# A change to a kernel

A Trainium2 kernel in raw Bass. Each change is traced through the code before it is run; then its result is given, and at the end why.

## The inputs

From the reference program:

~~~python
kernel_name = 'mk_hybrid_d1_jaxref_r8_b96e72'
~~~

The reference program's inputs, by name, type and shape:

~~~text
L0_attn_a_input_data: float32 [16, 256, 128]
L0_attn_a_qk: float32 [128, 128]
L0_attn_a_ov: float32 [128, 128]
L0_attn_b_ln1_g: float32 [128]
L0_attn_b_ln1_b: float32 [128]
L0_attn_b_w_in: float32 [128, 512]
L0_attn_b_w_conv: float32 [256, 4]
L0_attn_b_b_conv: float32 [256]
L0_attn_b_w_xproj: float32 [256, 96]
L0_attn_b_w_dt: float32 [64, 256]
L0_attn_b_b_dt: float32 [256]
L0_attn_b_A_log: float32 [256, 16]
L0_attn_b_Dp: float32 [256]
L0_attn_b_w_out: float32 [256, 128]
L0_attn_b_ln2_g: float32 [128]
L0_attn_b_ln2_b: float32 [128]
L0_attn_b_w_ff1: float32 [128, 512]
L0_attn_b_b_ff1: float32 [512]
L0_attn_b_w_ff2: float32 [512, 128]
L0_attn_b_b_ff2: float32 [128]
L0_ffn_Wg: float32 [128, 8]
L0_ffn_W1: float32 [8, 128, 256]
L0_ffn_W2: float32 [8, 256, 128]
~~~

## The kernel

This version passes the check below. Parts that the changes do not touch are left out, as marked.

~~~python
from contextlib import ExitStack
import concourse.bass as bass
from concourse import mybir
P = 128
ALU = mybir.AluOpType
ACT = mybir.ActivationFunctionType
# ... lines 7 to 12 stand in the diff
DIGITS = 15
class Chain:
    def __init__(self, eng, sem):
        self.eng, self.sem = eng, sem
        self.base, self.i, self.per, self.trips, self.k = 0, None, 0, 0, 0
    def loop(self, i, per, trips):
        self.base += self.k
        self.i, self.per, self.trips, self.k = i, per, trips, 0
    def end(self):
        assert self.k == self.per, (self.k, self.per)
        self.base += self.per * self.trips
        self.i, self.k = None, 0
    def step(self, ins):
        ins.then_inc(self.sem, 1)
        self.k += 1
    def wait(self):
        at = self.base + self.k
        self.eng.wait_ge(self.sem, at if self.i is None else self.i * self.per + at)
    def link(self, ins):
        self.step(ins)
        self.wait()
def hybrid_kernel(nc, x_in, qk, ov, ln1_g, ln1_b, w_in, w_conv, b_conv, w_xproj, w_dt, b_dt, A_log, Dp, w_out,
                  ln2_g, ln2_b, w_ff1, b_ff1, w_ff2, b_ff2, Wg, W1, W2, out, normed_rows, routed_out):
    B, S, D = x_in.shape
    T = B * S
    NT = T // P
    E = Wg.shape[1]
    F = W1.shape[2]
    FC = F // P
    CAP = max(1, T // E)
    RT = NT + E - 1
    TURNS = -(-NT // 3)
    DI, TAPS = w_conv.shape
    NB = DI // P
# ... lines 47 to 50 left out
    G = 512
    NG = T // G
# ... lines 53 to 57 left out
    R8 = 8
# ... lines 59 to 61 left out
    with ExitStack() as ctx:
        def sb(name, shape, dt=F32):
            return ctx.enter_context(nc.sbuf_tensor(name, shape, dt))
# ... lines 65 to 67 left out
        bank = [y_ps[:, k, :] for k in range(2)]
# ... lines 69 to 71 left out
        bank = [b[:, :] for b in bank]
        X = sb("X", [P, NT, D])
        r_delta = sb("r_delta", [P, NB, T])
        r_du = sb("r_du", [P, NB, T])
        r_xm = sb("r_xm", [P, NB, T])
        r_zs = sb("r_zs", [P, NB, T])
        delta, du, xm, zs = r_delta, r_du, r_xm, r_zs
        W1s = r_du[:, 0, 0:E * F].rearrange("p (e f) -> p e f", e=E)
# ... lines 80 to 90 stand in the diff
        mask, qk_s, ov_s = early[:, 0:S], early[:, S:S + D], early[:, S + D:S + 2 * D]
        wconv_row = early[0:1, 512:512 + TAPS * DI].rearrange("p (k c) -> p k c", k=TAPS)
        kcmp = early[:, 1536:1536 + RT * (E - 1)].rearrange("p (k e) -> p k e", e=E - 1)
        ktab = early[:, 1856:1856 + RT]
# ... lines 95 to 100 left out
        def carve(at, *shape):
            n = 1
            for k in shape:
                n *= k
            names = " ".join("abcd"[:len(shape)])
            v = work[:, at:at + n]
            if len(shape) > 1:
                v = v.rearrange(f"p ({names}) -> p {names}", **dict(zip("abcd", shape)))
            return v
# ... lines 110 to 125 left out
        fC = carve(3072, E, NT)
        incl = carve(3328, E, NT)
# ... lines 128 to 131 left out
        key_high = carve(4096, 2, P).bitcast(I32)
        key_low = carve(3072, 2, P).bitcast(I32)
        key_scaled = carve(3328, 2, P)
        key_rest = carve(2816, 2, P)
        thr_row = carve(4352, P)
        reached = carve(4480, 3, 2, P)
# ... lines 138 to 148 stand in the diff
        proj = carve(0, 2, G)
        pos_part = [carve(4096, NB, G), carve(2048, NB, G)]
        ln_part = [carve(5120, NB, G), carve(3072, NB, G)]
        xaT = carve(2048, B, SP_)
# ... lines 153 to 159 left out
        not_before_b = sb("not_before_b", [P, P], BF16)
        flag_b = sb("flag_b", [P, E, NT], BF16)
        cnt_b = sb("cnt_b", [P, E], BF16)
        resets = sb("resets", [P, E, NT])
# ... lines 164 to 171 stand in the diff
        to_signs = sb("to_signs", [P, 3], BF16)
        digits = sb("digits", [P, 3])
        below = sb("below", [P, 3])
        least = sb("least", [P, 1])
        base = sb("base", [P, 3])
        high = sb("high", [P, 1])
        high_i = sb("high_i", [P, 1], I32)
        low_i = sb("low_i", [P, 1], I32)
        cand = sb("cand", [P, 3])
        n_below = sb("n_below", [P, 3], BF16)
# ... lines 182 to 189 stand in the diff
        stats = sb("stats", [P, NT, 6])
        mean2 = sb("mean2", [P, NT])
        var4 = sb("var4", [P, NT])
# ... lines 193 to 206 left out
        dBuT = [wfold, dBuT1]
        duT = sb("duT", [P, 2, GT - 1, DI])
        C_bc2 = sb("C_bc2", [P, 2, G])
# ... lines 210 to 217 stand in the diff
        wdt_s = sb("wdt_s", [R, DI])
        bdt_s = sb("bdt_s", [P, NB])
        Aneg = sb("Aneg", [P, NB, N])
# ... lines 221 to 262 left out
        shifted, exps, kept = sem("f_shifted"), sem("f_exps"), sem("f_kept")
        hot_tile_made, source_ps, source_made = sem("f_hot_tile"), sem("f_source_ps"), sem("f_source")
        class Ffn:
            def __init__(self, l):
# ... lines 267 to 278 left out
                self.routed = sem(f"f{l}_routed")
                self.kept = kept
                self.hot_tile = hot_tile_made
                self.tile_ids = sem(f"f{l}_tile_ids")
                self.hot_place = sem(f"f{l}_hot_place")
                self.source_ps = source_ps
                self.source = source_made
# ... lines 286 to 344 left out
        def col(v, axis=1):
            return v.unsqueeze(axis)
        def over_tiles(v):
            return col(v, 2).broadcast_to([P, E, NT])
        def over_experts(v):
            return col(v, 1).broadcast_to([P, E, NT])
        def by_tile(v):
            return v.rearrange("p e j -> p j e")
        c_rows = routed_out[0:N * T // D, :].rearrange("(n a) d -> n (a d)", n=N)
        STEPS = NG * N
        def tokens_of(g):
            return slice(g * G, (g + 1) * G)
        def rows(routed, i):
            return routed[bass.ds(i * (3 * P), 3 * P), :].rearrange("(k p) d -> p k d", p=P)
# ... lines 359 to 376 left out
        BEHIND = 3
# ... lines 378 to 385 left out
        COUNT_BANK = (3, 1)
# ... lines 387 to 389 left out
        def _(sp):
# ... lines 391 to 395 left out
            sp.dma_start(wg_rows, Wg.rearrange("(a d) e -> a (d e)", a=1).broadcast_to([P, D * E])).then_inc(
# ... lines 397 to 405 left out
            with nc.allow_non_contiguous_dma(reason="small weights"):
# ... lines 407 to 421 left out
                ld(bff2_s, b_ff2.rearrange("(a d) -> a d", a=1).broadcast_to([3, D]))
            def keep_normed(f):
                sp.wait_ge(f.turn.xs, 1)
                sp.dma_start(normed_rows.rearrange("(j p) d -> p j d", p=P), XN).then_inc(f.kept, 16)
# ... lines 426 to 439 left out
            for m in range(STEPS):
# ... lines 441 to 443 left out
                sp.dma_start(C_bc[m % 3], c_rows[n:n + 1, tokens_of(g)].broadcast_to([P, G])).then_inc(s_C[m % 3], 16)
# ... lines 445 to 457 left out
        @block.gpsimd
        def _(pool):
            ch = Chain(pool, g_chain)
# ... lines 461 to 467 stand in the diff
            ch.link(pool.memset(mask[:, :], 0.0))
            ch.step(pool.affine_select(out=ident[:, :], in_=ident[:, :], compare_op=ALU.not_equal, fill=1.0, base=0,
                                       pattern=[[-1, P]], channel_multiplier=1))
            ch.link(pool.affine_select(out=mask[:, P:S], in_=mask[:, P:S], compare_op=ALU.is_ge, fill=MASKED, base=0,
                                       pattern=[[-1, P]], channel_multiplier=1))
# ... lines 473 to 480 stand in the diff
            ch.step(pool.iota(em8[:, :, :], [[1, E], [0, NT]], base=-E, channel_multiplier=0,
                              allow_small_or_imprecise_dtypes=True))
# ... lines 483 to 491 stand in the diff
                              allow_small_or_imprecise_dtypes=True))
            ch.step(pool.memset(to_signs[:, 0:2], 0.0))
            ch.step(pool.memset(to_signs[:, 2:3], float(CAP // P)))
            ch.link(pool.iota(kk[:, :, :], [[1, RT], [-1, E]], base=-1, channel_multiplier=0,
                              allow_small_or_imprecise_dtypes=True))
            ch.step(pool.iota(kk[:, :, E - 1], [[-1, RT]], base=RT - 1, channel_multiplier=0,
                              allow_small_or_imprecise_dtypes=True))
            ch.step(pool.affine_select(out=not_before_b[:, :], in_=not_before_b[:, :], compare_op=ALU.is_ge,
                                       fill=0.0, base=0, pattern=[[-1, P]], channel_multiplier=1))
            ch.step(pool.memset(resets[:, :, 0:1], 0.0))
            pairs = NT // 2
            blocks = same_expert[:, :].rearrange("p (e j) -> p e j", j=pairs)
            ch.step(pool.affine_select(out=blocks, in_=blocks, compare_op=ALU.is_ge, fill=0.0, base=0,
                                       pattern=[[-pairs, P // pairs], [0, pairs]], channel_multiplier=1))
            ch.wait()
            ch.step(pool.affine_select(out=blocks, in_=blocks, compare_op=ALU.is_ge, fill=0.0, base=pairs - 1,
                                       pattern=[[pairs, P // pairs], [0, pairs]], channel_multiplier=-1))
# ... lines 509 to 511 left out
            half = D * E // 2
            while half >= E:
                ch.link(pool.tensor_tensor(wg_rows[:, 0:half], wg_rows[:, 0:half], wg_rows[:, half:2 * half], ALU.add))
                half //= 2
            ch.link(pool.tensor_scalar(wg_rows[:, 0:E], wg_rows[:, 0:E], -1.0 / D, None, ALU.mult))
            pool.tensor_tensor(Wg_s[:, 0:E], Wg_s[:, 0:E], wg_rows[:, 0:E], ALU.add).then_inc(s_wide, 1)
            def routed(f):
                pool.wait_ge(f.source, f.n)
                pool.wait_ge(f.kept, 16 * f.n)
                for i in range(TURNS):
                    if i > 1:
                        pool.wait_ge(f.x_ps, i - 1)
                    for s in range(min(3, NT - i * 3)):
                        k = i * 3 + s
                        pool.indirect_dma_start(out=xin[:, i % 2, s, :], out_offset=None, in_=normed_rows,
                                                in_offset=bass.IndirectOffsetOnAxis(ap=source[:, k:k + 1],
                                                                                    axis=0)).then_inc(f.loaded[i % 2], 16)
                pool.wait_ge(f.stored, 16 * (RT // 3 + 1))
                for j in range(NT):
                    pool.indirect_dma_start(out=Y[:, j, :], out_offset=None, in_=routed_out,
                                            in_offset=bass.IndirectOffsetOnAxis(ap=pos[:, j:j + 1],
                                                                                axis=0)).then_inc(
                                                gathered[j // GT], 16)
            routed(ffn[0])
# ... lines 536 to 544 left out
            for m in range(STEPS):
                pool.wait_ge(c_h, m + 1)
                pool.wait_ge(s_C[m % 3], 16 * (m // 3 + 1))
                pool.tensor_tensor(h[:, m % 4], h[:, m % 4], col(C_bc[m % 3]).broadcast_to([P, NB, G]),
# ... lines 549 to 558 left out
            routed(ffn[1])
        @block.scalar
        def _(act):
            ch = Chain(act, a_chain)
            A = nc.scalar.activation
            act.preload_act_table(ACT.Exp)
            def attend(n, c=0):
# ... lines 566 to 568 left out
                if has(-1):
                    act.wait_ge(a_pT_ps, n + c)
                    A(pT_a[:, 1 - s], bank[1][:, 0:384], ACT.Copy).then_inc(a_pT, 1)
                if has(0):
                    act.wait_ge(a_max, (n * 2) + (2 * c + 2))
                    A(pr_a[:, s, 0:P], sc_a[:, s, 0:P], ACT.Exp, scale=-1.0, bias=nmax[:, s, 0:1],
                      accum_out=psum_e[:, s, 0:1])
                    A(pr_a[:, s, P:P + S], sc_a[:, s, P:P + S], ACT.Exp, scale=-1.0, bias=nmax[:, s, 1:2],
                      accum_out=psum_e[:, s, 1:2]).then_inc(a_exp, 1)
                if has(1):
                    act.wait_ge(a_uv_ps, n + (c + 2))
                    A(uv_a[:, 1 - s, 0:S], bank[3 - s][:, 0:S], ACT.Copy).then_inc(a_uv, 1)
                    if has(-1):
                        act.wait_ge(a_out_ps, n + c)
                    A(uv_a[:, 1 - s, S:2 * S], bank[3 - s][:, S:2 * S], ACT.Copy)
# ... lines 584 to 588 left out
            def tokens_turned(g):
                act.wait_ge(ffn[0].turn.ps, g + 1)
                A(xsT_t[g % 2], bank[TOKEN_BANK[g % 2]], ACT.Copy).then_inc(ffn[0].turn.xT, 1)
            def kept_logits(g):
                f = ffn[0]
                act.wait_ge(f.logits, g + 1)
                A(logits_s[:, :, g * GT:(g + 1) * GT],
                  bank[LOGIT_BANK][:, 0:GT * WIDE].rearrange("p (q w) -> p w q", w=WIDE)[:, 0:E, :],
                  ACT.Copy).then_inc(f.logits_s, 1)
# ... lines 598 to 609 left out
            def route_ffn(f):
                act.wait_ge(f.shifted, f.n)
                A(pe, pe, ACT.Exp).then_inc(f.exps, 1)
                def normed(start, n):
                    for j in range(start, min(start + n, NT)):
                        last = A(XN[:, j, :], X[:, j, :], ACT.Identity, scale=rs[:, j:j + 1], bias=nmr[:, j:j + 1])
# ... lines 616 to 619 left out
                A(key_scaled, key_high, ACT.Copy, scale=float(1 << LOW)).then_inc(f.signs, 1)
                for k in range(DIGITS):
                    act.wait_ge(f.tried, tries_made(k))
                    with nc.allow_low_precision(reason="even sums up to 256 are exact"):
# ... lines 624 to 631 stand in the diff
                        act.wait_ge(f.h_ps, i * 3 + (s + 1))
                        A(rhT[:, s], bank[s][:, 0:F], ACT.Gelu).then_inc(f.h, 1)
                with act.Fori(0, RT // 3) as i:
                    tiles(i)
            route_ffn(ffn[0])
            act.wait_ge(s_weights, 16 * (N_WEIGHTS - 1))
            ch.link(A(Aneg[:, :, :], Aneg[:, :, :], ACT.Exp))
            ch.link(A(Aneg[:, :, :], Aneg[:, :, :], ACT.Copy, scale=-1.0))
            act.preload_act_table(ACT.Silu)
            def second_block(g):
                act.wait_ge(m_conv, g + 1 + max(0, g - UNFOLDED))
                A(xm[:, 1, g * G:(g + 1) * G], conv_sum[:, g % 2], ACT.Silu, bias=bconv_s[:, 1:2]).then_inc(m_x1, 1)
                if g >= UNFOLDED:
                    act.wait_ge(m_conv, g + 2 + g - UNFOLDED)
                    A(xm[:, 0, tokens_of(g)], xm[:, 0, tokens_of(g)], ACT.Silu, bias=bconv_s[:, 0:1]).then_inc(m_xc, 1)
            def turned_group(g):
                act.wait_ge(m_turn.ps, g + 1)
                A(xaT[:, g * GB:(g + 1) * GB, PAD:SP_], bank[0].rearrange("p (q t) -> p q t", q=GB), ACT.Identity,
                  scale=g1[:, 0:1], bias=b1[:, 0:1]).then_inc(m_turn.xT, 1)
            def mixer_rows(g):
# ... lines 652 to 654 left out
                for q in range(GT):
                    j = g * GT + q
                    last = A(xs[:, g % 2, q, :], X[:, j, :], ACT.Identity, scale=rs2[:, j:j + 1],
# ... lines 658 to 663 left out
            for g in range(NG):
                at = slice(g * G, (g + 1) * G)
                if g < UNFOLDED:
                    turned_group(g + 1)
                    act.wait_ge(m_xc_ps, g + 1)
                    A(xm[:, 0, at], bank[2], ACT.Silu, bias=bconv_s[:, 0:1]).then_inc(m_xc, 1)
# ... lines 670 to 672 left out
                A(conv_sum[:, g % 2], bank[X1_BANK[g % 2]], ACT.Copy, scale=wconv_s[:, 1, PAD:TAPS]).then_inc(m_taps, 1)
                if g >= UNFOLDED:
                    act.wait_ge(m_xc_ps, g + 1)
                    A(xm[:, 0, at], bank[X0_BANK[g]], ACT.Copy, scale=wconv_s[:, 0, PAD:TAPS]).then_inc(m_taps, 1)
# ... lines 677 to 679 left out
                for b in range(NB):
                    last = A(zs[:, b, at], bank[4 + b], ACT.Silu)
# ... lines 682 to 686 left out
            def folded(g):
# ... lines 688 to 691 left out
                A(ln_part[s][:, 1], bank[5 + 2 * s], ACT.Abs, bias=bdt_s[:, 1:2]).then_inc(m_abs, 1)
                ch.step(A(ln_part[s][:, 0], bank[4 + 2 * s], ACT.Abs, bias=bdt_s[:, 0:1]))
                A(pos_part[s][:, 0], bank[4 + 2 * s], ACT.Relu, bias=bdt_s[:, 0:1]).then_inc(m_raw, 1)
            def softened(g):
# ... lines 696 to 698 left out
                ch.link(A(ln_part[s], ln_part[s], ACT.Exp, scale=-1.0))
                A(ln_part[s], ln_part[s], ACT.Ln, bias=one_c[:, 0:1]).then_inc(m_soft, 1)
            def turned_du(g, pair):
                act.wait_ge(c_uT_ps, g * 2 + (pair + 1))
                if pair == 0:
                    A(duT[:, g % 2, 0:2], bank[3].rearrange("p (k d) -> p k d", k=2), ACT.Copy).then_inc(c_uT, 1)
                else:
                    A(duT[:, g % 2, 2], bank[3][:, 0:DI], ACT.Copy)
                    if g > 1:
                        act.wait_ge(c_dBu, (g - 1) * N)
                    A(dBuT[g % 2][:, GT - 1, :], bank[3][:, DI:2 * DI], ACT.Copy).then_inc(c_uT, 1)
            def turned_y(g):
# ... lines 711 to 713 left out
                A(yT[g], y_ps[:, :, :].rearrange("p a (k d) -> p (a k) d", d=DI), ACT.Copy).then_inc(c_yT, 1)
            def scaled(m):
# ... lines 716 to 720 left out
                for k in range(GT - 2 if n in POOL_TURNS + DVE_TURNS else GT - 1):
                    last = A(dBuT[m % 2][:, k, :], duT[:, g % 2, k], ACT.Copy, scale=B_T[:, g * GT + k, n:n + 1])
# ... lines 723 to 727 left out
            def decayed(m):
# ... lines 729 to 733 left out
                for b in range(NB):
                    d = delta[:, b, tokens_of(g)].rearrange("p (q t) -> p q t", q=GB)[:, :, 1:S]
                    o = decay[:, m % 2, b, :].rearrange("p (q t) -> p q t", q=GB)[:, :, 1:S]
                    last = A(o, d, ACT.Exp, scale=Aneg[:, b, n:n + 1])
# ... lines 738 to 765 left out
            def mixed_rows(g):
                act.wait_ge(d_factors, g + 1)
                for q in range(GT):
                    at = slot(g, 0) + q
                    last = A(xs_d[:, q, :], XA[:, g * GT + q, :], ACT.Identity, scale=rs2[:, at:at + 1],
                             bias=nmr2[:, at:at + 1])
                last.then_inc(d_turn.xs, 1)
            def mixed_turned(g):
                act.wait_ge(d_turn.ps, g + 1)
                A(xsT_d, bank[5], ACT.Identity, scale=g2[:, 0:1], bias=b2[:, 0:1]).then_inc(d_turn.xT, 1)
            def hidden(g):
                for c in range(FFC):
                    act.wait_ge(d_h_ps, g * FFC + (c + 1))
                    A(hT[:, c], bank[HIDDEN_BANK[c]], ACT.Gelu_apprx_tanh, bias=bff1_s[:, c:c + 1]).then_inc(d_h, 1)
            def tokens_turned(g):
                act.wait_ge(f.turn.ps, g + 1)
                A(xsT[:, 1], bank[OUT_BANK], ACT.Copy).then_inc(f.turn.xT, 1)
            def kept(g):
                act.wait_ge(f.logits, g + 1)
                A(logits_s[:, :, g * GT:(g + 1) * GT],
                  bank[3][:, 0:GT * WIDE].rearrange("p (q w) -> p w q", w=WIDE)[:, 0:E, :],
                  ACT.Copy).then_inc(f.logits_s, 1)
# ... lines 788 to 805 left out
        def _(dve):
            V = nc.vector
            ch = Chain(dve, v_chain)
            def norm_factors(at=slice(0, NT), n=NT, kinds=slice(0, 1)):
                st, k = stats[:, at, :], kinds.stop - kinds.start
                mean, var = mean2[:, at], var4[:, at]
                v, t, r, o = vv[:, 0:k, at], t32[:, 0:k, at], factor[:, kinds, at], offset[:, kinds, at]
                ch.step(V.tensor_tensor(mean, st[:, :, 1], st[:, :, 4], ALU.add))
                ch.step(V.tensor_tensor(var, st[:, :, 1], st[:, :, 4], ALU.subtract))
# ... lines 815 to 821 left out
                ch.link(V.tensor_scalar(r.bitcast(I32), v.bitcast(I32), 1, None, ALU.logical_shift_right))
                ch.link(V.tensor_scalar(r.bitcast(I32), r.bitcast(I32), -1.0, float(0x5f3759df), ALU.mult, ALU.add))
# ... lines 824 to 827 left out
                ch.link(V.scalar_tensor_tensor(out=o, in0=col(mean).broadcast_to([P, k, n]), scalar=-0.5,
# ... lines 829 to 841 left out
            norm_factors(slice(0, NT // 4), NT // 4)
# ... lines 843 to 880 left out
            norm_factors(slice(NT // 4, NT), NT * 3 // 4)
# ... lines 882 to 889 left out
            norm_factors(slice(0, NT), NT)
            dve.wait_ge(s_const, 1)
            def route_ffn(f, n):
                logits = logits_s
                dve.wait_ge(f.logits_s, NG)
                ch.link(V.tensor_reduce(tl, by_tile(logits), AX, ALU.max))
                ch.link(V.tensor_tensor(pe, logits, over_experts(tl), ALU.subtract))
                V.tensor_tensor(pe, pe, over_experts(rs), ALU.mult).then_inc(f.shifted, 1)
                dve.wait_ge(f.exps, f.n)
                ch.link(V.tensor_reduce(tl, by_tile(pe), AX, ALU.add))
                ch.link(V.reciprocal(tl, tl))
                V.tensor_tensor(prob, pe, over_experts(tl), ALU.mult).then_inc(f.to_turn, 1)
                def first_tries(k):
                    V.tensor_scalar(cand[:, :], digits[:, :], float(4 ** (k - 1)), -0.5, ALU.mult,
# ... lines 904 to 906 left out
                turned = bank[4][:, 0:2 * P].rearrange("p (h t) -> p h t", h=2).bitcast(I32)
                V.tensor_scalar(key_high, turned, LOW, None, ALU.logical_shift_right).then_inc(f.tried, 1)
                ch.step(V.tensor_scalar(key_low, turned, (1 << LOW) - 1, None, ALU.bitwise_and))
                def three(v):
                    return v.broadcast_to([P, 3])
                for k in range(DIGITS):
                    unit = float(4 ** ((HIGH_DIGITS if k < HIGH_DIGITS else DIGITS) - 1 - k))
                    keys = key_high if k < HIGH_DIGITS else key_rest
                    dve.wait_ge(f.tried, tries_made(k))
                    with nc.allow_low_precision(reason="counts up to 256 are exact"):
# ... lines 917 to 920 left out
                    if unit > 1:
                        ch.step(V.scalar_tensor_tensor(out=base[:, :], in0=below[:, :], scalar=unit / 4,
# ... lines 923 to 926 left out
                    ch.link(V.tensor_scalar(enough[:, :], bank[COUNT_BANK[k % 2]][:, 0:3], T - CAP + 0.5, 0.0,
                                            ALU.is_le, ALU.add, accum_out=digit[:, :]))
                    if unit > 1:
                        V.scalar_tensor_tensor(out=cand[:, :], in0=three(digit[:, :]), scalar=unit,
                                               in1=base[:, :], op0=ALU.mult, op1=ALU.add).then_inc(f.tried, 1)
                    elif k < HIGH_DIGITS:
                        first_tries(DIGITS - HIGH_DIGITS)
                        ch.link(V.tensor_scalar(high[:, :], digit[:, :], least[:, :], float(1 << LOW), ALU.add,
                                                ALU.mult))
                        dve.wait_ge(f.signs, 1)
                        V.scalar_tensor_tensor(out=key_rest, in0=key_scaled, scalar=high[:, :], in1=key_low,
                                               op0=ALU.subtract, op1=ALU.add).then_inc(f.tried, 1)
# ... lines 939 to 941 left out
                V.tensor_tensor(thr_row.bitcast(I32), low_i[:, :].broadcast_to([P, P]),
                                high_i[:, :].broadcast_to([P, P]), ALU.bitwise_or).then_inc(f.to_turn, 1)
                dve.wait_ge(f.turned, 2)
                thr = over_tiles(bank[4][:, 0:P].rearrange("p (e j) -> p e j", e=E)[:, :, 0])
                equal = flag_b[:, :, :]
                V.tensor_tensor(equal, prob, thr, ALU.is_equal).then_inc(f.flags, 1)
                ch.link(V.tensor_tensor(above, prob, thr, ALU.is_gt))
# ... lines 949 to 961 stand in the diff
                                               op1=ALU.mult))
                ch.link(V.tensor_tensor(sel, first, above, ALU.add))
                with nc.allow_low_precision(reason="whole numbers"):
                    ch.link(V.tensor_reduce(tl_b, by_tile(sel), AX, ALU.max))
                ch.link(V.tensor_tensor(sel, sel, over_experts(tl_b), ALU.subtract))
                ch.link(V.scalar_tensor_tensor(out=fA, in0=sel, scalar=2.0, in1=prob, op0=ALU.mult, op1=ALU.add))
                ch.link(V.tensor_reduce(gate[:, :], by_tile(fA), AX, ALU.max))
                ch.link(V.tensor_tensor(fB, fA, over_experts(gate[:, :]), ALU.is_equal))
                ch.link(V.tensor_tensor(fB, fB, em8[:, :, :], ALU.mult))
                with nc.allow_low_precision(reason="whole numbers"):
                    ch.link(V.tensor_reduce(tl_b, by_tile(fB), AX, ALU.min))
# ... lines 973 to 1009 stand in the diff
                ch.link(V.tensor_tensor(ktab[:, :], ktab[:, :], kk[:, :, E - 1], ALU.min))
                three = ktab[:, :].rearrange("p (i s) -> p i s", s=3)
                ch.link(V.scalar_tensor_tensor(out=three[:, :, 1], in0=three[:, :, 2], scalar=float(E),
                                               in1=three[:, :, 1], op0=ALU.mult, op1=ALU.add))
                V.scalar_tensor_tensor(out=etab[:, :], in0=three[:, :, 1], scalar=float(E), in1=three[:, :, 0],
# ... lines 1015 to 1022 stand in the diff
                    if not first:
                        dve.wait_ge(f.h_ps, i * 3)
                    for s in range(3):
# ... lines 1026 to 1054 left out
            V.tensor_tensor(wfold[:, :, 0:P], col(win_s[:, 0:P]).broadcast_to([P, TAPS, P]),
# ... lines 1056 to 1063 left out
            ch.link(V.tensor_tensor(bff2_rest, bff2_s, bff2_hi, ALU.subtract))
# ... lines 1065 to 1067 left out
            ch.link(V.tensor_tensor(bff2_low, bff2_rest, bff2_mid, ALU.subtract))
# ... lines 1069 to 1075 left out
            def factors(g, n):
                norm_factors(slice(g * GT, (g + n) * GT), n * GT, slice(0, 2))
# ... lines 1078 to 1125 left out
            def soft(g):
                at = tokens_of(g)
                dve.wait_ge(m_relu, g + 1)
                dve.wait_ge(m_soft, g + 1)
                V.tensor_tensor(delta[:, :, at], pos_part[g % 2], ln_part[g % 2], ALU.add).then_inc(m_delta, 1)
                dve.wait_ge(m_delta, g + 1)
                V.tensor_tensor(du[:, :, at], delta[:, :, at], xm[:, :, at], ALU.mult).then_inc(m_du, 1)
# ... lines 1133 to 1142 left out
            def scaled_last(pair):
# ... lines 1144 to 1146 left out
                V.tensor_tensor(diagB[:, pair % 2], col(bank[2][:, 0:P]).broadcast_to([P, 2, P]),
                                col(B_T[:, g * GT + GT - 1, n:n + 2], 2).broadcast_to([P, 2, P]),
# ... lines 1149 to 1203 left out
            def factors_of(i):
# ... lines 1205 to 1211 left out
                if i >= BEHIND:
                    at, tiles = slot(i, 1), slice((i - BEHIND) * GT, (i - BEHIND + 1) * GT)
# ... lines 1214 to 1245 left out
        def _(pe_):
            mm, tr = nc.tensor.matmul, nc.tensor.transpose
# ... lines 1248 to 1256 left out
            def weighted(n, c=0):
# ... lines 1258 to 1261 left out
                mm(bank[6 + r][:, 0:P], pT_a[:, r, 0:P], v[0], start=True, stop=True)
                mm(bank[6 + r][:, P:S], pT_a[:, r, P:2 * P], v[0], start=True, stop=False)
                mm(bank[6 + r][:, P:S], pT_a[:, r, 2 * P:3 * P], v[1], start=False, stop=True).then_inc(a_out_ps, 1)
            def attend(n, c=0):
# ... lines 1266 to 1276 left out
                if has(0):
                    pe_.wait_ge(a_uv, n + (c + 1))
                    mm(bank[4 + s][:, 0:P], uv_a[:, s, 0:P], xT_a[:, s, 0:P], start=True, stop=True)
                    mm(bank[4 + s][:, P:P + S], uv_a[:, s, P:S], xT_a[:, s, :], start=True,
# ... lines 1281 to 1283 left out
                if has(1):
                    pe_.wait_ge(a_xT, n + (c + 2))
                    mm(bank[2 + r][:, 0:S], qk_s[:, :], xT_a[:, r], start=True, stop=True)
                    for k in range(2):
                        last = mm(bank[2 + r][:, S + k * P:S + (k + 1) * P], xT_a[:, r, k * P:(k + 1) * P],
# ... lines 1289 to 1305 left out
            def logits(g):
# ... lines 1307 to 1310 left out
                for q in range(GT):
                    last = mm(bank[LOGIT_BANK][:, q * WIDE:(q + 1) * WIDE], xsT_t[g % 2][:, q * P:(q + 1) * P],
# ... lines 1313 to 1332 left out
            def route_ffn(f, n):
                def counted_from(k):
                    mm(bank[COUNT_BANK[k % 2]][:, 0:3], ones_b[:, :], to_signs[:, :], start=True, stop=False,
# ... lines 1336 to 1342 left out
                for k in range(DIGITS):
                    at = bank[COUNT_BANK[k % 2]]
                    pe_.wait_ge(f.signs, k + 2)
                    pe_.wait_ge(f.flags, k + 1)
                    mm(at[:, 0:3], same_expert[:, :], n_below[:, :], start=False, stop=True,
# ... lines 1348 to 1354 left out
                mm(bank[1][:, 0:E * NT], ones_b[:, :], flags, start=True, stop=True)
                mm(bank[0][:, 0:E * NT], not_before_b[:, :], flags, start=True, stop=False).then_inc(f.counts, 1)
                pe_.wait_ge(f.flags, DIGITS + 2)
                mm(bank[0][:, 0:E * NT], ones_b[:, :], over_tiles(cnt_b[:, :]), start=False, stop=True).then_inc(
                    f.counts, 1)
# ... lines 1360 to 1371 stand in the diff
                pe_.wait_ge(s_experts[n], 16 * 2 * E)
                pe_.sem_inc(f.y, 1)
                def turned_tiles(m, u, turned=3):
# ... lines 1375 to 1378 left out
                def tiles(m, u, turned=3):
# ... lines 1380 to 1383 left out
                    for s in range(3):
                        rows_of = sorted_xT[:, bass.ds(i * 3 + s + behind[s], 1), :].rearrange("p a t -> p (a t)")
                        for c in range(FC):
                            last = mm(bank[s][:, c * P:(c + 1) * P], W1x[:, s, c * P:(c + 1) * P], rows_of,
# ... lines 1388 to 1392 left out
                    for s in range(3):
                        pe_.wait_ge(f.h, i * 3 + (s + 1))
                        for c in range(FC):
                            last = mm(bank[7][:, s * P:(s + 1) * P], rhT[:, s, c * P:(c + 1) * P],
# ... lines 1397 to 1407 left out
            for k in range(TAPS):
                last = mm(bank[6][:, k * P:(k + 1) * P], ones_row[0:1, :], wconv_row[0:1, k, 0:P], start=True,
# ... lines 1410 to 1421 left out
            def project(g):
# ... lines 1423 to 1426 left out
                for b in range(NB):
                    last = mm(bank[g % 2][0:PR, :], wx_s[:, b, :], xm[:, b, tokens_of(g)], start=(b == 0),
                              stop=(b == NB - 1))
                last.then_inc(m_dt_ps, 1)
            def in_proj(g):
                seqs = slice(g * GB, (g + 1) * GB)
                pe_.wait_ge(m_turn.xT, g + 1)
                pe_.wait_ge(m_xc, min(g, UNFOLDED) + 1)
                if g < UNFOLDED:
                    for k in range(TAPS):
                        last = mm(bank[2], wfold[:, k, 0:P], xaT[:, seqs, k:k + S], start=(k == 0),
# ... lines 1438 to 1444 left out
                mm(bank[X1_BANK[g % 2]], win_s[:, P:2 * P], xaT[:, seqs, PAD:SP_], start=True,
                   stop=True).then_inc(m_x1_ps, 1)
                if g >= UNFOLDED:
                    mm(bank[X0_BANK[g]], win_s[:, 0:P], xaT[:, seqs, PAD:SP_], start=True,
# ... lines 1449 to 1452 left out
                for b in range(NB):
                    last = mm(bank[4 + b], win_s[:, DI + b * P:DI + (b + 1) * P], xaT[:, seqs, PAD:SP_],
# ... lines 1455 to 1460 left out
            def to_raw(g):
# ... lines 1462 to 1467 left out
                for b in range(NB):
                    last = mm(bank[4 + g % 2 * 2 + b], wdt_s[:, b * P:(b + 1) * P], proj[0:R, g % 2], start=True,
# ... lines 1470 to 1478 left out
            def turned_du(g, pair):
# ... lines 1480 to 1484 left out
                for k in range(2):
                    at = g * G + (pair * 2 + k) * P
                    for b in range(NB):
                        last = tr(bank[3][:, k * DI + b * P:k * DI + (b + 1) * P], du[:, b, at:at + P], ident[:, :])
                last.then_inc(c_uT_ps, 1)
            def turned_dBu(m):
# ... lines 1491 to 1508 left out
                for b in range(NB):
                    last = mm(decay_ps[:, m % 2, b, G - P:G], dBuT[g % 2][:, GT - 1, b * P:(b + 1) * P],
                              diagB[:, m // 2 % 2, m % 2], start=True, stop=True)
                last.then_inc(c_dBu, 1)
            def summed(m):
# ... lines 1514 to 1517 left out
                for k in range(GT):
                    for b in range(NB):
                        at = k % 2 * DI + b * P
# ... lines 1521 to 1661 left out
~~~

## The check

Each version is built for the chip and then run in the instruction-level simulator with its race detector on. The run must end, and the outputs must be finite and agree with the reference within bounds. A version can fail by a data race, a semaphore race, a deadlock, NaN or inf, wrong values, a read of memory that it has not written, or a refusal by the build. The simulator fills memory that was never written with NaN and refuses most reads of bytes that still belong to an earlier tile.

## Change 1, to the kernel above

~~~diff
--- before.py
+++ after.py
@@ -7,6 +7,7 @@
 AX = mybir.AxisListType.X
 F32 = mybir.dt.float32
 BF16 = mybir.dt.bfloat16
+F16 = mybir.dt.float16
 I32 = mybir.dt.int32
 EPS = 1e-5
 MASKED = -1e30
@@ -80,11 +81,11 @@
         W2s = r_du[:, 0, E * F:2 * E * F].rearrange("p (e c d) -> p e c d", e=E, c=FC)
         conv_sum = r_du[:, 0, 0:2 * G].rearrange("p (s t) -> p s t", s=2)
         XN = r_zs[:, 0, :].rearrange("p (j d) -> p j d", j=NT)
-        hot_place = r_zs[:, 0, 0:NT * P // 2].bitcast(BF16).rearrange("p (q s r) -> p q s r", q=NT // R8, r=R8)
-        hot_tile = r_zs[:, 0, NT * P // 2:(P + NT) * NT // 2].bitcast(BF16).rearrange("p (q k r) -> p q k r",
-                                                                                      q=NT // R8, r=R8)
-        tile_ids = r_zs[:, 0, (P + NT) * NT // 2:(P + 3 * NT) * NT // 2].bitcast(BF16).rearrange(
-            "p (c q k r) -> p c q k r", c=2, q=NT // R8, r=R8)
+        hot_place = r_zs[:, 0, 0:NT * P // 2].bitcast(F16).rearrange("p (q s r) -> p q s r", q=NT // R8, r=R8)
+        hot_tile = r_zs[:, 0, NT * P // 2:(P + NT) * NT // 2].bitcast(F16).rearrange("p (q k r) -> p q k r",
+                                                                                    q=NT // R8, r=R8)
+        tile_ids = r_zs[:, 0, (P + NT) * NT // 2:(P + 2 * NT) * NT // 2].bitcast(F16).rearrange(
+            "p (q k r) -> p q k r", q=NT // R8, r=R8)
         Y = r_zs[:, 1, :].rearrange("p (j d) -> p j d", j=NT)
         XA = r_delta[:, 0, :].rearrange("p (j d) -> p j d", j=NT)
         early = r_delta[:, 1, :]
@@ -138,11 +139,10 @@
         xin = carve(4096, 2, 3, P)
         sorted_xT = r_xm[:, :, :].rearrange("p b t -> p (b t)")[:, 0:(RT + E - 1) * P].rearrange(
             "p (k t) -> p k t", t=P)
-        place = carve(3872, NT).bitcast(I32)
-        tile_no = carve(3904, NT).bitcast(I32)
+        slot_no = carve(3872, NT).bitcast(I32)
         pair_at = carve(4000, NT)
-        tile_b = carve(3936, NT // 2).bitcast(BF16)
-        place_b = carve(3968, NT // 2).bitcast(BF16)
+        tile_b = carve(3936, NT // 2).bitcast(F16)
+        place_b = carve(3968, NT // 2).bitcast(F16)
         W1x = carve(0, 3, F)
         rhT = carve(768, 3, F)
         ry = carve(1536, 3, P)
@@ -164,8 +164,7 @@
         em8 = sb("em8", [P, E, NT], BF16)
         kk = sb("kk", [P, RT, E])
         source = sb("source", [P, NT], I32)
-        tiles_j = sb("tiles_j", [P, NT], BF16)
-        rows_p = sb("rows_p", [P, 1])
+        token_no = sb("token_no", [P, NT], F16)
         diagB = r_du[:, 1, 0:4 * P].rearrange("p (s k t) -> p s k t", s=2, k=2)
         etab = sb("etab", [P, RT // 3], I32)
         same_expert = sb("same_expert", [P, P], BF16)
@@ -182,8 +181,6 @@
         enough = sb("enough", [P, 3])
         digit = sb("digit", [P, 1])
         e8i = sb("e8i", [P, E], I32)
-        ones_e = sb("ones_e", [P, E])
-        starts = sb("starts", [P, E + 1])
         gate = sb("gate", [P, NT])
         pos = sb("pos", [P, NT], I32)
         one_c = sb("one_c", [P, 1])
@@ -210,8 +207,8 @@
         C_bc = [C_bc2[:, 0], C_bc2[:, 1], win_s[:, :]]
         B_T = sb("B_T", [P, NT, N])
         tables = wfold[:, :, :].rearrange("p k c -> p (k c)")
-        places = tables[:, 0:P * R8 // 2].bitcast(BF16).rearrange("p (s r) -> p s r", r=R8)
-        tiles_k = tables[:, P * R8 // 2:(P + NT) * R8 // 2].bitcast(BF16).rearrange("p (k r) -> p k r", r=R8)
+        places = tables[:, 0:P * R8 // 2].bitcast(F16).rearrange("p (s r) -> p s r", r=R8)
+        tiles_k = tables[:, P * R8 // 2:(P + NT) * R8 // 2].bitcast(F16).rearrange("p (k r) -> p k r", r=R8)
         bconv_s = sb("bconv_s", [P, NB])
         wconv_s = sb("wconv_s", [P, NB, TAPS])
         wx_s = sb("wx_s", [P, NB, R + 2 * N])
@@ -461,7 +458,7 @@
             def slot_tables():
                 pool.iota(places, [[1, P], [0, R8]], base=0, channel_multiplier=0,
                           allow_small_or_imprecise_dtypes=True).then_inc(s_tables, 1)
-                pool.iota(tiles_k, [[1, NT], [0, R8]], base=0, channel_multiplier=0,
+                pool.iota(tiles_k, [[P, NT], [0, R8]], base=0, channel_multiplier=0,
                           allow_small_or_imprecise_dtypes=True).then_inc(s_tables, 1)
             pool.memset(Wg_s[:, :], 0.0).then_inc(s_wide, 1)
             ch.step(pool.memset(ident[:, :], 0.0))
@@ -473,8 +470,6 @@
             pool.sem_inc(s_first_const, 1)
             ch.step(pool.memset(not_before_b[:, :], -1.0))
             ch.step(pool.memset(resets[:, :, :], 1.0))
-            ch.step(pool.memset(starts[:, :], 0.0))
-            ch.step(pool.memset(ones_e[:, :], 1.0))
             ch.step(pool.memset(ones_b[:, :], 1.0))
             ch.step(pool.memset(ones_row[:, :], 1.0))
             ch.step(pool.memset(one_c[:, :], 1.0))
@@ -483,9 +478,7 @@
             slot_tables()
             ch.step(pool.iota(below[:, :], [[1, 3]], base=-3, channel_multiplier=0,
                               allow_small_or_imprecise_dtypes=True))
-            ch.step(pool.iota(tiles_j[:, :], [[1, NT]], base=0, channel_multiplier=0,
-                              allow_small_or_imprecise_dtypes=True))
-            ch.step(pool.iota(rows_p[:, :], [[0, 1]], base=0, channel_multiplier=1,
+            ch.step(pool.iota(token_no[:, :], [[P, NT]], base=-T // 2, channel_multiplier=1,
                               allow_small_or_imprecise_dtypes=True))
             ch.step(pool.memset(same_expert[:, :], 1.0))
             ch.step(pool.iota(digits[:, :], [[1, 3]], base=1, channel_multiplier=0,
@@ -624,8 +617,6 @@
                         A(reached[:, 2], key_high if k < HIGH_DIGITS else key_rest, ACT.Sign, scale=-1.0,
                           bias=cand[:, 2:3], accum_out=n_below[:, 2:3]).then_inc(f.signs, 1)
                     normed(ROWS_FIRST + k * ROWS_A_DIGIT, ROWS_A_DIGIT)
-                act.wait_ge(f.hot_tile, f.n)
-                A(tile_ids[:, 0], hot_tile, ACT.Copy, scale=rows_p[:, 0:1]).then_inc(f.tile_ids, 1)
                 act.preload_act_table(ACT.Gelu)
                 def tiles(i):
                     for s in range(3):
@@ -949,13 +940,12 @@
                 with nc.allow_low_precision(reason="counts up to 32 are exact"):
                     V.tensor_reduce(cnt_b[:, :], above, AX, ALU.add).then_inc(f.flags, 1)
                 within = bank[0][:, 0:E * NT].rearrange("p (e j) -> p e j", e=E)
-                def totals_scan():
-                    return V.tensor_tensor_scan(incl.rearrange("p e j -> p (e j)"),
-                                                resets[:, :, :].rearrange("p e j -> p (e j)"), bank[1][:, 0:E * NT],
-                                                0.0, ALU.mult, ALU.add)
+                def totals_scan(kept):
+                    return V.tensor_tensor_scan(incl.rearrange("p e j -> p (e j)"), kept, bank[1][:, 0:E * NT], 0.0,
+                                                ALU.mult, ALU.add)
                 dve.wait_ge(s_const, 1)
                 dve.wait_ge(f.counts, DIGITS + 1)
-                ch.link(totals_scan())
+                ch.link(totals_scan(resets[:, :, :].rearrange("p e j -> p (e j)")))
                 dve.wait_ge(f.counts, DIGITS + 2)
                 ch.link(V.tensor_tensor(fC, incl, within, ALU.add))
                 ch.link(V.scalar_tensor_tensor(out=first, in0=fC, scalar=float(CAP), in1=equal, op0=ALU.is_lt,
@@ -973,37 +963,38 @@
                 mine = flag_b[:, :, :]
                 V.tensor_tensor(mine, em8[:, :, :], over_experts(tl_b), ALU.is_equal).then_inc(f.flags, 1)
                 dve.wait_ge(f.counts, DIGITS + 3)
-                ch.link(totals_scan())
-                ch.step(V.tensor_tensor_scan(starts[:, 1:E + 1], ones_e[:, :], incl[:, :, NT - 1], 0.0, ALU.mult,
-                                             ALU.add))
+                ch.link(totals_scan(one_c[:, 0:1].broadcast_to([P, E * NT])))
                 ch.link(V.tensor_tensor(fC, incl, within, ALU.add))
-                ch.link(V.tensor_tensor(fC, fC, over_tiles(starts[:, 0:E]), ALU.add))
                 ch.link(V.tensor_tensor(fC, fC, mine, ALU.mult))
                 with nc.allow_low_precision(reason="whole numbers"):
-                    V.tensor_reduce(pos[:, :], by_tile(fC), AX, ALU.add).then_inc(f.routed, 1)
+                    V.tensor_reduce(slot_no, by_tile(fC), AX, ALU.add).then_inc(f.routed, 1)
                 dve.wait_ge(f.routed, 1)
-                ch.step(V.tensor_scalar(tile_no, pos[:, :], P.bit_length() - 1, None, ALU.logical_shift_right))
-                ch.link(V.tensor_scalar(place, pos[:, :], P - 1, None, ALU.bitwise_and))
-                ch.step(V.tensor_copy(tile_b, tile_no))
-                ch.link(V.tensor_copy(place_b, place))
+                with nc.allow_low_precision(reason="whole numbers that 16 bits hold"):
+                    ch.link(V.tensor_scalar(place_b, slot_no, P - 1, None, ALU.bitwise_and))
+                    ch.link(V.tensor_tensor(tile_b, slot_no, place_b, ALU.subtract))
                 dve.wait_ge(f.kept, 16 * f.n)
                 dve.wait_ge(s_tables, 2 * n + 2)
-                eights = (NT // R8, NT, R8)
-                def each(v):
-                    return col(v.rearrange("p (q r) -> p q r", r=R8), 2).broadcast_to([P, *eights])
-                hot = V.tensor_tensor(hot_tile, col(tiles_k, 1).broadcast_to([P, *eights]), each(tile_b),
-                                      ALU.is_equal)
-                hot.then_inc(f.hot_tile, 1)
-                dve.wait_ge(f.hot_tile, f.n)
-                V.tensor_tensor(tile_ids[:, 1], hot_tile, each(tiles_j[:, :]), ALU.mult).then_inc(f.tile_ids, 1)
-                for q in range(NT // R8):
+                def hot_places(q):
                     V.tensor_tensor(hot_place[:, q], places,
                                     col(place_b[:, q * R8:(q + 1) * R8], 1).broadcast_to([P, P, R8]),
                                     ALU.is_equal).then_inc(f.hot_place, 1)
+                halves = (NT // R8 // 2, NT, R8)
+                for half in range(2):
+                    at = slice(half * halves[0], (half + 1) * halves[0])
+                    def each(v):
+                        return col(v.rearrange("p (q r) -> p q r", r=R8)[:, at], 2).broadcast_to([P, *halves])
+                    V.tensor_tensor(hot_tile[:, at], col(tiles_k, 1).broadcast_to([P, *halves]), each(tile_b),
+                                    ALU.is_equal).then_inc(f.hot_tile, 1)
+                    dve.wait_ge(f.hot_tile, f.n * 2 - 1 + half)
+                    with nc.allow_low_precision(reason="whole numbers from -2048 to 2047"):
+                        V.tensor_tensor(tile_ids[:, at], hot_tile[:, at], each(token_no[:, :]),
+                                        ALU.mult).then_inc(f.tile_ids, 1)
+                    for q in range(at.start, at.stop):
+                        hot_places(q)
                 ch.step(V.tensor_scalar(pair_at, tl_b, float(E), float(P), ALU.add, ALU.mult))
-                ch.link(V.tensor_copy(e8i[:, :], starts[:, 1:E + 1]))
+                ch.link(V.tensor_copy(e8i[:, :], incl[:, :, NT - 1]))
                 ch.link(V.tensor_scalar(e8i[:, :], e8i[:, :], P.bit_length() - 1, None, ALU.logical_shift_right))
-                ch.step(V.tensor_tensor(pos[:, :], pos[:, :], pair_at, ALU.add))
+                ch.step(V.tensor_tensor(pos[:, :], slot_no, pair_at, ALU.add))
                 ch.link(V.tensor_tensor(kcmp[:, :, :], col(e8i[:, 0:E - 1]).broadcast_to([P, RT, E - 1]),
                                         kk[:, :, 0:E - 1], ALU.is_gt))
                 ch.link(V.tensor_reduce(ktab[:, :], kcmp[:, :, :], AX, ALU.add))
@@ -1015,8 +1006,7 @@
                                        op0=ALU.mult, op1=ALU.add).then_inc(f.routed, 1)
                 dve.wait_ge(f.routed, 2)
                 dve.wait_ge(f.source_ps, f.n)
-                ch.link(V.tensor_scalar(ktab[:, 0:NT], bank[2][:, NT:2 * NT], float(P), None, ALU.mult))
-                V.tensor_tensor(source[:, :], ktab[:, 0:NT], bank[2][:, 0:NT], ALU.add).then_inc(f.source, 1)
+                V.tensor_scalar(source[:, :], bank[2][:, 0:NT], float(T // 2), None, ALU.add).then_inc(f.source, 1)
                 def turned_tiles(i, first=False, turned=3):
                     three = dve.value_load(etab[0:1, bass.ds(i, 1)], min_val=0, max_val=E ** 3 - 1)
                     behind = [three % E, three // E % E, three // (E * E)]
@@ -1360,12 +1350,12 @@
                 pe_.wait_ge(f.flags, DIGITS + 3)
                 mm(bank[1][:, 0:E * NT], ones_b[:, :], flags, start=True, stop=True)
                 mm(bank[0][:, 0:E * NT], not_before_b[:, :], flags, start=True, stop=True).then_inc(f.counts, 1)
-                pe_.wait_ge(f.tile_ids, 2)
                 for j in range(NT):
                     q, r = j // R8, j % R8
                     if r == 0:
+                        pe_.wait_ge(f.tile_ids, q * 2 * R8 // NT + 1)
                         pe_.wait_ge(f.hot_place, q + 1)
-                    last = mm(bank[2][:, 0:2 * NT], hot_place[:, q, :, r], tile_ids[:, :, q, :, r],
+                    last = mm(bank[2][:, 0:NT], hot_place[:, q, :, r], tile_ids[:, q, :, r],
                               start=(j == 0), stop=(j == NT - 1))
                 last.then_inc(f.source_ps, 1)
                 pe_.wait_ge(f.routed, 2)
~~~

### Trace

1. Hunks in diff order.
 - `F16` is added.
 - `hot_place`, `hot_tile` and `tile_ids` become fp16 views of `r_zs[:, 0]`; `tile_ids` loses its axis of two.
 - `place` and `tile_no` go. `slot_no` (int32) takes 3872; `tile_b` and `place_b` become fp16.
 - `tiles_j`, `rows_p`, `ones_e` and `starts` go; `token_no` fp16 comes.
 - `places` and `tiles_k` become fp16, and `tiles_k` steps by 128.
 - The Pool memsets and iotas follow those names.
 - ACT loses its `f.hot_tile` wait and the `tile_ids[:, 0]` write.
 - DVE: `totals_scan(kept)`, one running scan, a new slot split, work in halves, and `source` in one instruction.
 - PE: the `tile_ids` wait moves into the loop, and bank 2 takes NT columns.

2. Shapes. `fC` at 3072 and `incl` at 3328 hold E·NT, so E·NT is at most 256. The values E=8, NT=32, T=4096, RT=39 fit: `kcmp` needs 39·7=273 of its 320 words. fp16 `hot_place` is 4·128·8=4096 elements in 2048 words; `hot_tile` is 4·32·8=1024 in 512 words; `tile_ids` is 1024 in 512, from (128+32)·16=2560 to 3072. None overlap.

3. Are the fp16 numbers exact? `token_no` is -2048+p+128j, running from -2048 to -2048+127+3968=2047, all exact in fp16. `tiles_k` reaches 3968, a multiple of 128, exact. `places` reaches 127. Each token has one slot, so the matmul adds at most one nonzero product per output; adding `float(T // 2)` restores 0..4095. The intended arithmetic holds.

4. Does one scan replace scan plus starts? Formerly `incl` restarted per expert through `resets`, and `starts[:, 0:E]` added earlier experts' totals. With `one_c` broadcast as multiplier the scan carries across experts, so the sum is the same. `incl[:, :, NT - 1]` is then the cumulative end per expert, equal to the old `starts[:, 1:E + 1]`. `one_c` is written by Pool's `memset(one_c[:, :], 1.0)`, and DVE has `dve.wait_ge(s_const, 1)` before routing. The first scan still passes `resets`.

5. Semaphore values. `f.hot_tile` is shared by both layers and now receives two increments per layer. The waits `f.n * 2 - 1 + half` give 1, 2 for f.n=1 and 3, 4 for f.n=2, matching increments from DVE alone. `f.tile_ids` is per layer: PE waits `q * 2 * R8 // NT + 1`, that is 1, 1, 2, 2 for q=0..3. Half 0 covers q=0, 1 and half 1 covers q=2, 3. `f.hot_place` reaches q+1 in order. No wait exceeds its supply, and the PE increments that DVE waits for before producing these come ahead of PE's waits on them.

6. Removed waits. ACT's wait on `f.hot_tile` guarded its read of `hot_tile` and its write of `tile_ids[:, 0]` over XN's bytes, and both are gone. ACT then fills `rhT` only after `act.wait_ge(f.h_ps, i * 3 + (s + 1))`, behind PE's matmuls. The removed `ktab` link before `source` served `ktab` alone; the new instruction reads bank 2 after `dve.wait_ge(f.source_ps, f.n)`.

7. Same-engine hazards on DVE. `slot_no` is followed by `dve.wait_ge(f.routed, 1)`; `place_b` and `tile_b` are both `ch.link`, which waits. The overwrite of XN's bytes still follows `dve.wait_ge(f.kept, 16 * f.n)`. Each `hot_tile` half is waited on before its product. `pos` is written by `ch.step` and covered by the next `ch.link`. `slot_no` ends at 3904, below `tile_b` at 3936 and `pair_at` at 4000, and no printed write reaches it before `pos`. The ordering is complete on the printed lines.

8. Is each new operand legal and meaningful? The line is `V.tensor_scalar(place_b, slot_no, P - 1, None, ALU.bitwise_and)`, int32 in, fp16 out. The removed code put the AND into int32 `place` and converted with `V.tensor_copy(place_b, place)`. Other bitwise outputs printed, `key_low`, `key_high`, `e8i`, `thr_row.bitcast(I32)`, `r.bitcast(I32)`, are all 32-bit integers. The Trainium skill, on DVE raw-bit mode, states that stream converters pass raw bits and that a 16-bit stream gets the low 16 bits written back (its stated case is uint16). No integer-to-float conversion is then available.

9. Followed by hand: slot 133 has 133 & 127 = 5. As raw bits fp16 receives 0x0005, which is 5·2^-24, not 5.0. `tile_b` is then 133 minus about 3e-7, computed in fp32 and rounded to fp16 133, not 128. Comparison with `tiles_k` (0, 128, ...) fails, and `places` holds 5.0, so `hot_place` fails too. Only slots that are multiples of 128 match. For slot 0 the row is right; for slot 1 nothing matches, so bank 2 holds 0.

10. Consequence: bank 2 was fully written by PE, so nothing is unwritten or NaN. `source` becomes 0+2048=2048 for almost every slot, an in-range row. The indirect loads fetch token 2048 over and over, while `pos` is still computed from `slot_no` and gathers these wrong rows. The outputs are finite and wrong in layer 0 already.

11. Could it end otherwise? If the AND result is instead converted numerically on the write, `place_b`=5, `tile_b`=128 and everything above closes. A builder check on the dtypes of a bitwise instruction would refuse it; the skill does not state such a check. The `allow_low_precision` block says nothing about conversion.

12. Weighing: ranges, semaphores, scans and buffer reuse all hold. The one fault is the bitwise result written to fp16 without conversion, certain on every schedule if raw-bit mode acts as stated. The forecast is wrong finite values, with a build refusal the nearest alternative and a numeric conversion the route to a pass.

Verdict before the run: it gives wrong values (chance of passing: 40 in 100).

### Result

The version was refused by the build.

~~~text
AssertionError: tensor_scalar: the bit-vector op pair op0=bitwise_and, op1=bypass needs in0 and out of the same dtype, got in0 dt.int32 and out dt.float16 (the compiler back end: "TSP bitVec op cannot do cast, so input/output dtype must match")
  line 1649, in kernel: hybrid_kernel(nc, *args)
  line 796, in hybrid_kernel: @block.vector
  line 1042, in _: route_ffn(ffn[0], 0)
  line 973, in route_ffn: ch.link(V.tensor_scalar(place_b, slot_no, P - 1, None, ALU.bitwise_and))
~~~

## Trying a fix

Steps 8 and 11 found it. The message's `in0 dt.int32` is `slot_no` and its `out dt.float16` is `place_b`. The AND needs an int32 output; an arithmetic instruction must then convert. Words 3904 to 3936, left by `tile_no`, can hold it. No other printed bitwise line mixes dtypes.

~~~diff
--- before.py
+++ after.py
@@ -141,4 +141,5 @@
             "p (k t) -> p k t", t=P)
         slot_no = carve(3872, NT).bitcast(I32)
+        place = carve(3904, NT).bitcast(I32)
         pair_at = carve(4000, NT)
         tile_b = carve(3936, NT // 2).bitcast(F16)
@@ -970,7 +971,8 @@
                     V.tensor_reduce(slot_no, by_tile(fC), AX, ALU.add).then_inc(f.routed, 1)
                 dve.wait_ge(f.routed, 1)
+                ch.link(V.tensor_scalar(place, slot_no, P - 1, None, ALU.bitwise_and))
                 with nc.allow_low_precision(reason="whole numbers that 16 bits hold"):
-                    ch.link(V.tensor_scalar(place_b, slot_no, P - 1, None, ALU.bitwise_and))
-                    ch.link(V.tensor_tensor(tile_b, slot_no, place_b, ALU.subtract))
+                    ch.step(V.tensor_copy(place_b, place))
+                    ch.link(V.tensor_tensor(tile_b, slot_no, place, ALU.subtract))
                 dve.wait_ge(f.kept, 16 * f.n)
                 dve.wait_ge(s_tables, 2 * n + 2)
~~~

The AND is now int32 to int32, and the copy and the subtraction convert to fp16. For slot 133 they give 5 and 128, both exact. The first link orders the AND before both readers, and the last link waits for both writes. `place` ends where `tile_b` begins, at 3936. What remains is a second fault that the refusal hid, such as an fp16 rule of the build or the split waits; the traced ranges and counts make that less likely. Chance of passing: 84 in 100.

The patched version passed the check.

The run confirms that an int32 `place`, converted by `tensor_copy` and `subtract`, builds and gives outputs within bounds; the patched version was not run on a chip. The patch cures the fault for the check. It gives up the fold of AND and conversion, restoring one copy and 32 words. `pos` could hold the AND's result instead, being free until `pos[:, :], slot_no, pair_at`. "An arithmetic instruction must then convert" is false: `V.tensor_copy(place_b, place)` converts too.

## Why change 1 failed

The deciding rule comes from the build's message: a bit-vector instruction cannot cast, so its input and output need one dtype. The Trainium skill's raw-bit mode, in which the stream converters pass raw bits, agrees with it. Before the change an int32 `place` took the AND's result, and a separate `V.tensor_copy(place_b, place)` did the conversion.

On a chip. The build refuses this version, so no program exists and nothing reaches a chip.

The trace in hindsight. Step 11 named the actual outcome, "A builder check on the dtypes of a bitwise instruction would refuse it", but gave it too little weight. Step 12 ranked wrong values first and the refusal only as the nearest alternative. It assumed that an int32 to fp16 bitwise operation could be built at all.

Step 8 already held the evidence: the other bitwise outputs that it lists are all 32-bit, and the removed code spent a separate `tensor_copy` on the conversion. If raw-bit mode offers no cast, a requested cast is an operand mismatch, which a build can reject before any value is computed.

Steps 9 and 10 follow the values of a program that was never built; their figures are not run. The trace found the right line and operand pair but misjudged how it fails. Its findings on the semaphore counts, the scan and the fp16 ranges were not contradicted: the patched version leaves the counts of step 5 and the scan lines as they were, keeps `token_no`, `places`, `tiles_k`, `tile_b` and `place_b` in fp16, and passes. That run tested them together, so it proves none of them alone.

To carry over. When a change folds a conversion into a bit-vector operation, such as `bitwise_and`, `bitwise_or` or a logical shift, by giving it a different output dtype, compare the input and output dtypes first: the builder refuses such an instruction, so a separate copy or arithmetic instruction has to convert.
